# A change to a kernel

A Trainium2 kernel in Tile for eight cores. Each change is traced through the code before it is run; then its result is given, and at the end why.

## The inputs

From the reference program:

~~~python
kernel_name = 'mk_recurrent_d2_jaxref_r8_622134'
~~~

The reference program's inputs, by name, type and shape, before any split over the cores:

~~~text
L0_attn_x: bfloat16 [16, 256, 256]
L0_attn_nu_log: bfloat16 [32]
L0_attn_theta_log: bfloat16 [32]
L0_attn_B_re: bfloat16 [32, 256]
L0_attn_B_im: bfloat16 [32, 256]
L0_attn_C_re: bfloat16 [256, 32]
L0_attn_C_im: bfloat16 [256, 32]
L0_attn_D: bfloat16 [256]
L0_ffn_proj1: bfloat16 [1024, 256]
L0_ffn_proj1_bias: bfloat16 [1024]
L0_ffn_proj2: bfloat16 [256, 1024]
L0_ffn_proj2_bias: bfloat16 [256]
L0_ffn_gate_w: bfloat16 [256, 8]
L1_attn_Wq: bfloat16 [256, 3072]
L1_attn_Wkv_a: bfloat16 [256, 128]
L1_attn_kv_norm_w: bfloat16 [64]
L1_attn_Wkv_b: bfloat16 [64, 4096]
L1_attn_Wo: bfloat16 [2048, 256]
L1_ffn_base_w: bfloat16 [256, 256]
L1_ffn_base_b: bfloat16 [256]
L1_ffn_router_w: bfloat16 [8, 256]
L1_ffn_router_b: bfloat16 [8]
L1_ffn_lora_A: bfloat16 [8, 256, 16]
L1_ffn_lora_B: bfloat16 [8, 16, 256]
~~~

## The kernel

This version passes the check below.

~~~python
import ml_dtypes
import numpy as np
import concourse.bass as bass
import concourse.tile as tile
from concourse import mybir
from concourse.libnrt import PhysicalAddress
from concourse.replica_groups import get_dma_mask_from_physical, logical_to_physical_core_id
F32 = mybir.dt.float32
BF = mybir.dt.bfloat16
ACT = mybir.ActivationFunctionType
ALU = mybir.AluOpType
AX = mybir.AxisListType
MUL, ADD, SUB = ALU.mult, ALU.add, ALU.subtract
PI = float(np.pi)
SCALE = float(1.0 / np.sqrt(192.0))
MAGIC = 12582912.0
C1 = 6.28125
C2 = float(2 * np.pi - 6.28125)
CORES = ("core_a", "core_b", "hbm")
GROUP = [list(range(8))]
def input_shard_spec():
    return {
        "L0_attn_x": (CORES, None, None),
        "L1_attn_Wq": (None, CORES),
        "L1_attn_Wkv_b": (None, CORES),
        "L1_attn_Wo": (CORES, None),
    }
class _InOrder:
    def __init__(self, tc, engine):
        self.tc, self.engine, self.on = tc, engine, False
    def __getattr__(self, name):
        emit = getattr(self.engine, name)
        def call(*args, **kwargs):
            ins = emit(*args, **kwargs)
            if self.on:
                self.tc.keep_in_program_order(ins)
            return ins
        return call
def _consts():
    bf = ml_dtypes.bfloat16
    ident = np.eye(128, dtype=np.float32)
    src = np.array([0] * 32 + [1] * 32 + [0] * 32 + [1] * 32)
    dst = np.array([0] * 32 + [1] * 32 + [1] * 32 + [0] * 32)
    lane = np.arange(128) % 32
    dup = ((src[:, None] == dst[None, :]) & (lane[:, None] == lane[None, :])).astype(np.float32)
    one = np.zeros((128, 128), dtype=np.float32)
    one[0] = 1.0
    freqs = 1.0 / 10000.0 ** (np.arange(0, 64, 2, dtype=np.float32) / np.float32(64.0))
    t = np.arange(256, dtype=np.float32)
    ang = (t[:, None] * freqs[None, :].astype(np.float32)).astype(np.float64)
    cos, sin = np.cos(ang), np.sin(ang)
    cosT = np.concatenate([cos.T] * 4, axis=0)
    sinT = np.concatenate([sin.T, -sin.T] * 2, axis=0)
    first = np.concatenate([ident, dup, one], axis=1).astype(bf)
    trig = np.concatenate([cosT, sinT], axis=1).astype(bf)
    tok = np.stack([np.concatenate([cos, cos], 1), np.concatenate([sin, sin], 1)], axis=1)
    tok = tok.reshape(2, 128, 2, 64).transpose(1, 2, 0, 3).reshape(128, 256).astype(np.float32)
    return first, trig, tok
def kernel(tc, ins, outs):
    nc = tc.nc
    out = outs[0]
    first_np, trig_np, tok_np = _consts()
    first_d = nc.inline_tensor(first_np, name="cfirst")
    trig_d = nc.inline_tensor(trig_np, name="ctrig")
    tok_d = nc.inline_tensor(tok_np, name="ctok")
    V, S, G, T = (_InOrder(tc, e) for e in (nc.vector, nc.scalar, nc.gpsimd, nc.tensor))
    with (
        tc.tile_pool(name="w", bufs=1) as w,
        tc.tile_pool(name="wk", bufs=2) as wk,
        tc.tile_pool(name="ps", bufs=2, space=bass.MemoryType.PSUM) as ps,
    ):
        def sb(shape, dt, name):
            return w.tile(shape, dt, name=name)
        def pa(shape, dt=F32, name="pa"):
            return ps.tile(list(shape), dt, name=name, tag="a", bufs=4)
        def pS(shape, dt=F32, name="pS"):
            return ps.tile(list(shape), dt, name=name, tag="S", bufs=2)
        x = sb([128, 4, 256], BF, "x")
        xv = ins["L0_attn_x"][:].rearrange("b (t p) d -> p (b t) d", p=128)
        cb = sb([128, 384], BF, "cb")
        ident, dup, one = cb[:, 0:128], cb[:, 128:256], cb[:, 256:384]
        vec = sb([10, 128], BF, "vec")
        dummy = sb([128, 1], F32, "dummy")
        V.memset(dummy[:], 0.0)
        heat = sb([128, 512], BF, "heat")
        V.memset(heat[:], 0.0)
        ph = pS((128, 2, 512))
        def warm(n, pin=True):
            for i in range(n):
                ins = T.matmul(ph[:, i % 2, :], heat[:, 0:128], heat[:], start=True, stop=True)
                if pin:
                    tc.keep_in_program_order(ins)
        warm(7, False)
        vec2 = sb([2, 32], BF, "vec2")
        nc.sync.dma_start(x[:, 0:2], xv[:, 0:2])
        nc.scalar.dma_start(cb[:], first_d[:])
        nc.sync.dma_start(vec2[0:1, :], ins["L0_attn_theta_log"][:].unsqueeze(0))
        nc.scalar.dma_start(vec2[1:2, :], ins["L0_attn_nu_log"][:].unsqueeze(0))
        nc.sync.dma_start(x[:, 2:4], xv[:, 2:4])
        S.activation(dummy[:], dummy[:], ACT.Exp)
        p1 = sb([128, 8, 256], BF, "p1")
        nc.sync.dma_start(p1[:], ins["L0_ffn_proj1"][:].rearrange("(t p) e -> p t e", p=128))
        G.dma_start(vec[0:8, :], ins["L0_ffn_proj1_bias"][:].rearrange("(t p) -> t p", p=128))
        G.dma_start(vec[8:10, :], ins["L0_attn_D"][:].rearrange("(t p) -> t p", p=128))
        bb = sb([64, 256], BF, "bb")
        nc.scalar.dma_start(bb[0:32, :], ins["L0_attn_B_re"][:])
        nc.scalar.dma_start(bb[32:64, :], ins["L0_attn_B_im"][:])
        wqs = sb([128, 2, 384], BF, "wqs")
        nc.sync.dma_start(wqs[:], ins["L1_attn_Wq"][:].rearrange("(t p) e -> p t e", p=128))
        kvb = sb([64, 512], BF, "kvb")
        nc.sync.dma_start(kvb[:], ins["L1_attn_Wkv_b"][:])
        wos = sb([128, 2, 256], BF, "wos")
        nc.sync.dma_start(wos[:], ins["L1_attn_Wo"][:].rearrange("(h p) e -> p h e", p=128))
        p2 = sb([128, 2, 1024], BF, "p2")
        nc.sync.dma_start(p2[:], ins["L0_ffn_proj2"][:].rearrange("(t p) h -> p t h", p=128))
        cc = sb([128, 2, 64], BF, "cc")
        nc.sync.dma_start(cc[:, :, 0:32], ins["L0_attn_C_re"][:].rearrange("(t p) n -> p t n", p=128))
        nc.sync.dma_start(cc[:, :, 32:64], ins["L0_attn_C_im"][:].rearrange("(t p) n -> p t n", p=128))
        rows = sb([128, 520], BF, "rows")
        tt = sb([128, 256], F32, "tt")
        G.iota(tt[:], [[1, 256]], base=0, channel_multiplier=0, allow_small_or_imprecise_dtypes=True)
        G.memset(rows[:], 0.0)
        nc.sync.dma_start(rows[0:1, 0:256], ins["L0_ffn_proj2_bias"][:].unsqueeze(0))
        wkva = sb([128, 2, 128], BF, "wkva")
        nc.sync.dma_start(wkva[:], ins["L1_attn_Wkv_a"][:].rearrange("(t p) e -> p t e", p=128))
        tg = sb([128, 2, 256], BF, "tg")
        nc.sync.dma_start(tg[:].rearrange("p c t -> p (c t)"), trig_d[:])
        tok = sb([128, 2, 2, 64], F32, "tok")
        nc.sync.dma_start(tok[:].rearrange("p c t n -> p (c t n)"), tok_d[:])
        kvw = sb([128, 64], BF, "kvw")
        nc.sync.dma_start(kvw[:], ins["L1_attn_kv_norm_w"][:].partition_broadcast(128))
        bw = sb([128, 2, 256], BF, "bw")
        nc.sync.dma_start(bw[:], ins["L1_ffn_base_w"][:].rearrange("(t p) e -> p t e", p=128))
        rw = sb([8, 256], BF, "rw")
        nc.sync.dma_start(rw[:], ins["L1_ffn_router_w"][:])
        nc.sync.dma_start(rows[0:1, 256:512], ins["L1_ffn_base_b"][:].unsqueeze(0))
        nc.sync.dma_start(rows[0:1, 512:520], ins["L1_ffn_router_b"][:].unsqueeze(0))
        la = sb([128, 2, 8, 16], BF, "la")
        for k in range(2):
            nc.sync.dma_start(la[:, k], ins["L1_ffn_lora_A"][:, k * 128:(k + 1) * 128, :].rearrange("e p r -> p e r"))
        lb = sb([128, 256], BF, "lb")
        nc.sync.dma_start(lb[:], ins["L1_ffn_lora_B"][:].rearrange("e r d -> (e r) d"))
        nhalf = sb([128, 2], F32, "nhalf")
        V.memset(nhalf[:], -0.5)
        half = sb([128, 1], F32, "half")
        V.memset(half[:], 0.5)
        off = sb([128, 1], F32, "off")
        V.memset(off[0:64], 0.25)
        V.memset(off[64:128], 0.0)
        sgn = sb([128, 1], F32, "sgn")
        V.memset(sgn[0:96], 1.0)
        V.memset(sgn[96:128], -1.0)
        def transpose_batch(src, dst, nm):
            p = pa([128, 2, 256], BF, nm)
            for k in range(2):
                for i in range(2):
                    T.transpose(p[:, k, i * 128:(i + 1) * 128], src[:, i, k * 128:(k + 1) * 128], ident)
            V.tensor_copy(dst[:], p[:])
        xnT = [sb([128, 2, 256], BF, f"xnT{b}") for b in range(2)]
        p1T = sb([128, 2, 1024], BF, "p1T")
        vT = sb([128, 10], F32, "vT")
        tn = sb([128, 2], F32, "tn")
        vb = sb([128, 8], F32, "vb")
        sm = sb([128, 8], F32, "sm")
        rn = sb([128, 4], F32, "rn")
        trig1 = sb([128, 256], F32, "trig1")
        trig2 = sb([128, 256], F32, "trig2")
        trn = sb([128, 256], F32, "trn")
        rt = sb([128, 256], F32, "rt")
        bT = sb([128, 2, 128], BF, "bT")
        p2T = sb([128, 8, 256], BF, "p2T")
        ccx = sb([128, 2, 128], BF, "ccx")
        cT = sb([128, 256], BF, "cT")
        dD = sb([128, 2, 128], BF, "dD")
        pay = sb([128, 3, 256], BF, "pay")
        wt = sb([128, 8, 768], BF, "wt")
        wka = sb([128, 2, 128], BF, "wka")
        l0n = {}
        xns = [wk.tile([128, 2, 256], BF, name="xn") for b in range(2)]
        for b in range(2):
            l0n[b] = [wk.tile([128, 2, n], F32, name=nm) for nm, n in (("l0st", 6), ("l0mv", 2), ("l0rs", 1))]
        def l0_bn(b, i):
            V.bn_stats(l0n[b][0][:, i, :], x[:, 2 * b + i, :])
        def l0_aggr(b, i):
            V.bn_aggr(l0n[b][1][:, i, :], l0n[b][0][:, i, :])
        def l0_rstd(b):
            st, mv, rs = l0n[b]
            V.tensor_scalar(rs[:, :, 0], mv[:, :, 1], 1e-5, None, ADD)
            G.tensor_tensor(rs[:, :, 0], rs[:, :, 0], nhalf[:], ALU.pow)
        def l0_apply(b, i):
            st, mv, rs = l0n[b]
            V.tensor_scalar(xns[b][:, i, :], x[:, 2 * b + i, :], mv[:, i, 0:1], rs[:, i, 0:1], SUB, MUL)
        def l0_xt(b):
            transpose_batch(xns[b], xnT[b], "xnTp")
        def p1_transpose(k):
            p = pa((128, 1024), BF)
            for h in range(8):
                T.transpose(p[:, h * 128:(h + 1) * 128], p1[:, h, k * 128:(k + 1) * 128], ident)
            if k:
                V.tensor_copy(p1T[:, k, :], p[:])
            else:
                S.copy(p1T[:, k, :], p[:])
        def vec_columns():
            vp = pa((128, 10), BF)
            T.transpose(vp[:], vec[:], ident[0:10, 0:10])
            V.tensor_copy(vT[:], vp[:])
        def gelu_bias():
            V.scalar_tensor_tensor(vb[:], trig2[:, 0:8], 0.0, vT[:, 0:8], MUL, ADD)
        def phase_load():
            vr = sb([2, 4, 32], BF, "vr")
            V.tensor_copy(vr[:], vec2[:].unsqueeze(1).to_broadcast([2, 4, 32]))
            vp = pS((128, 2), BF)
            T.transpose(vp[:], vr[:].rearrange("p a n -> p (a n)"), ident[0:2, 0:2])
            V.tensor_copy(tn[:], vp[:])
            S.activation(sm[:, 3:4], tn[:, 0:1], ACT.Exp)
            S.activation(sm[:, 0:1], tn[:, 1:2], ACT.Exp)
        def phase_step(n):
            if n == 0:
                V.tensor_scalar(rn[:, 0:1], sm[:, 3:4], 1.0 / (2 * PI), None, MUL)
                V.tensor_scalar(sm[:, 1:2], sm[:, 0:1], 1.0, None, ADD)
                S.activation(sm[:, 2:3], sm[:, 1:2], ACT.Exp, scale=-1.0)
                S.activation(dummy[:], sm[:, 2:3], ACT.Sin)
            elif n == 1:
                V.tensor_scalar(rn[:, 1:2], rn[:, 0:1], MAGIC, MAGIC, ADD, SUB)
            elif n == 2:
                V.scalar_tensor_tensor(rn[:, 2:3], rn[:, 1:2], -C1, sm[:, 3:4], MUL, ADD)
            elif n == 3:
                V.scalar_tensor_tensor(rn[:, 3:4], rn[:, 1:2], -C2, rn[:, 2:3], MUL, ADD)
            elif n == 4:
                V.tensor_scalar(sm[:, 4:5], rn[:, 3:4], 1.0 / (2 * PI), None, MUL)
            elif n == 5:
                V.tensor_scalar(trig2[:], tt[:], sm[:, 4:5], off[:], MUL, ADD)
            elif n == 6:
                V.tensor_scalar(trn[:], trig2[:], MAGIC, MAGIC, ADD, SUB)
            else:
                V.tensor_tensor(trig2[:], trig2[:], trn[:], SUB)
                S.activation(trig2[:], trig2[:], ACT.Sin, scale=6.283185)
                S.activation(dummy[:], trig2[:, 0:1], ACT.Gelu)
        def decay_small():
            V.tensor_tensor(sm[:, 5:6], sm[:, 2:3], sm[:, 2:3], MUL)
            V.tensor_scalar(sm[:, 5:6], sm[:, 5:6], -1.0, 1.0, MUL, ADD)
            V.tensor_scalar(sm[:, 5:6], sm[:, 5:6], 0.0, None, ALU.max)
            G.tensor_tensor(sm[:, 5:6], sm[:, 5:6], half[:], ALU.pow)
            G.tensor_scalar(rt[:], tt[:], 0.0, sm[:, 2:3], MUL, ADD)
        def decay_big():
            V.tensor_tensor(sm[:, 6:7], sm[:, 5:6], sgn[:], MUL)
            V.tensor_scalar(trig1[:], trig2[:], sm[:, 6:7], None, MUL)
        def b_transpose():
            p = pa((128, 2, 64), BF)
            for k in range(2):
                T.transpose(p[:, k, :], bb[:, k * 128:(k + 1) * 128], ident[0:64, 0:64])
            V.tensor_copy(bT[:, :, 0:64], p[:])
            V.tensor_copy(bT[:, :, 64:96], p[:, :, 32:64])
            V.tensor_copy(bT[:, :, 96:128], p[:, :, 0:32])
        def p2_transpose(e):
            p = pa((128, 8, 128), BF)
            for h in range(8):
                T.transpose(p[:, h, :], p2[:, e, h * 128:(h + 1) * 128], ident)
            V.tensor_copy(p2T[:, :, e * 128:(e + 1) * 128], p[:])
        def c_transpose():
            G.tensor_copy(ccx[:, :, 0:32], cc[:, :, 0:32])
            G.tensor_scalar(ccx[:, :, 32:64], cc[:, :, 32:64], -1.0, None, MUL)
            G.tensor_scalar(ccx[:, :, 64:96], cc[:, :, 0:32], -1.0, None, MUL)
            G.tensor_scalar(ccx[:, :, 96:128], cc[:, :, 32:64], -1.0, None, MUL)
            p = pa((128, 256), BF)
            for k in range(2):
                T.transpose(p[:, k * 128:(k + 1) * 128], ccx[:, k, :], ident)
            V.tensor_scalar(cT[:], p[:], 0.5, None, MUL)
            for k in range(2):
                G.tensor_scalar(dD[:, k, :], ident, vT[:, 8 + k:9 + k], 0.5, MUL, MUL)
        fold = sb([128, 768], BF, "fold")
        def fold_weights():
            for k in range(2):
                G.tensor_copy(pay[:, 1, k * 128:(k + 1) * 128].rearrange("p (h j i) -> p h j i", h=2, j=2),
                              wqs[:, k, :].rearrange("p (h x) -> p h x", h=2)[:, :, 128:192].rearrange("p h (i j) -> p h j i", j=2))
            p = pa((128, 768), BF)
            for hh in range(2):
                for k in range(2):
                    T.transpose(p[:, hh * 256 + k * 128:hh * 256 + (k + 1) * 128], wqs[:, k, hh * 192:hh * 192 + 128], ident)
            for j in range(4):
                T.transpose(p[:, 512 + j * 64:576 + j * 64], kvb[:, j * 128:(j + 1) * 128], ident[0:64, 0:64])
            V.tensor_copy(fold[:], p[:])
        def fold_send():
            p = pa((128, 2, 256))
            for k in range(2):
                for hh in range(2):
                    T.matmul(p[:, 0, k * 128 + hh * 64:k * 128 + hh * 64 + 64], fold[:, hh * 256 + k * 128:hh * 256 + (k + 1) * 128],
                             fold[:, 512 + 2 * hh * 64:576 + 2 * hh * 64], start=True, stop=True)
            for hh in range(2):
                T.matmul(p[hh * 64:hh * 64 + 64, 1, :], fold[:, 576 + 2 * hh * 64:640 + 2 * hh * 64], wos[:, hh, :], start=True, stop=True)
            l0n["pay"] = p
        def pay_send():
            V.tensor_copy(pay[:, 0:3:2, :], l0n["pay"][:])
            with tc.collective(replica_groups=GROUP, shared_outs=[wt[:]], sems=1) as cx0:
                inc = cx0.remote_dma_broadcast_einops(wt[:], pay[:].rearrange("p a c -> p (a c)"), remote_sem=cx0.sems[0], repeat="R p f -> S p R f")
                cx0.wait_inc(cx0.sems[0], inc, acquire=[wt[:]])
        def l1_wka():
            G.tensor_scalar(kvw8[:], kvw[:], 8.0, None, MUL)
            G.tensor_copy(wka[:, :, 0:64], wkva[:, :, 0:64])
            G.tensor_copy(wka[:, :, 64:128].rearrange("p k (j i) -> p k j i", j=2), wkva[:, :, 64:128].rearrange("p k (i j) -> p k j i", j=2))
        def half_silu(fs):
            ts = [wk.tile([128, 256], F32, name="glt", bufs=4) for f in fs]
            us = [wk.tile([128, 256], F32, name="glu", bufs=6) for f in fs]
            for t, f in zip(ts, fs):
                S.activation(t[:], f, ACT.Tanh, scale=0.5)
            for t, u, f in zip(ts, us, fs):
                V.scalar_tensor_tensor(u[:], t[:], 1.0, f, ADD, MUL)
            return us
        x1 = sb([128, 4, 256], F32, "x1")
        every = [[sb([128, 8, 512], BF, "every0")], [sb([128, 8, 256], BF, f"every1{n}") for n in range(2)]]
        hTs, vvs, xmT, xlT, pps, xms = {}, {}, {}, {}, {}, {}
        def l0_hidden(b, h2):
            if h2 == 0:
                hTs[b] = wk.tile([128, 8, 256], BF, name="hT")
            hT = hTs[b]
            p = pa((128, 2, 256))
            for j in range(2):
                h = 2 * h2 + j
                for k in range(2):
                    T.matmul(p[:, j, :], p1T[:, k, h * 128:(h + 1) * 128], xnT[b][:, k, :], start=k == 0, stop=k == 1)
            for j in range(2):
                h = 2 * h2 + j
                S.activation(hT[:, h, :], p[:, j, :], ACT.Gelu, bias=vb[:, h:h + 1])
        def l0_scan(b):
            pu = pS((128, 2, 512))
            for k in range(2):
                T.matmul(pu[:, 0, 0:256], bT[:, k, :], xnT[b][:, k, :], start=k == 0, stop=k == 1)
            uu = wk.tile([128, 256], BF, name="uu")
            V.tensor_tensor(uu[:], pu[:, 0, 0:256], trig1[:], MUL)
            pps[b] = (pu, uu)
        def l0_scan2(b):
            pu, uu = pps[b]
            T.matmul(pu[:, 1, 0:256], dup, uu[:], start=True, stop=True)
            gg = wk.tile([128, 256], F32, name="gg")
            V.tensor_tensor_scan(gg[:], rt[:], pu[:, 1, 0:256], 0.0, MUL, ADD)
            vv = wk.tile([128, 256], BF, name="vv")
            l0n["gg", b] = gg
            vvs[b] = vv
        def l0_scan3(b):
            V.tensor_tensor(vvs[b][:], l0n["gg", b][:], trig2[:], MUL)
        def l0_out(b, j):
            pps[b, j] = pa((128, 512))
            pp, hT, vv = pps[b, j], hTs[b], vvs[b]
            ts = slice(j * 128, (j + 1) * 128)
            f = pp[:, 0:256]
            y = pp[:, 256:512]
            T.matmul(f, one, rows[:, 0:256], start=True, stop=False)
            for h in range(8):
                T.matmul(f, hT[:, h, ts], p2T[:, h, :], start=False, stop=h == 7)
            T.matmul(y, vv[:, ts], cT[:], start=True, stop=False)
            for k in range(2):
                T.matmul(y[:, k * 128:(k + 1) * 128], xnT[b][:, k, ts], dD[:, k, :], start=False, stop=k == 1)
        def l0_tail(b):
            xms[b] = [wk.tile([128, 2, 256], BF, name="xm"), wk.tile([128, 2, 256], F32, name="xf"), wk.tile([128, 2, 256], BF, name="xl"),
                      wk.tile([128, 2, 6], F32, name="l1st"), wk.tile([128, 2, 2], F32, name="l1mv"), wk.tile([128, 2, 2], F32, name="l1rs"),
                      [wk.tile([128, 256], F32, name="glu", bufs=6) for j in range(2)]]
        def tail_step(b, *steps):
            xm, xf, xl, st, mv, rs, us = xms[b]
            for n, j in steps:
                i = 2 * b + j
                u, f, y = us[j], pps[b, j][:, 0:256], pps[b, j][:, 256:512]
                if n == 9:
                    l0n["t", j] = wk.tile([128, 256], F32, name="glt", bufs=4)
                    S.activation(l0n["t", j][:], f, ACT.Tanh, scale=0.5)
                elif n == 0:
                    t = l0n["t", j]
                    V.scalar_tensor_tensor(u[:], t[:], 1.0, f, ADD, MUL)
                elif n == 1:
                    V.tensor_tensor(u[:], u[:], y, MUL)
                elif n == 2:
                    V.tensor_tensor(x1[:, i, :], u[:], x[:, i, :], ADD)
                elif n == 3:
                    V.bn_stats(st[:, j, :], x1[:, i, :])
                elif n == 4:
                    V.bn_aggr(mv[:, j, :], st[:, j, :])
                elif n == 5:
                    V.tensor_scalar(rs[:, j, 0:1], mv[:, j, 1:2], 1e-5, None, ADD)
                    G.tensor_tensor(rs[:, j, 0:1], rs[:, j, 0:1], nhalf[:, 0:1], ALU.pow)
                elif n == 6:
                    V.tensor_scalar(xm[:, j, :], x1[:, i, :], mv[:, j, 0:1], rs[:, j, 0:1], SUB, MUL)
                elif n == 7:
                    V.tensor_scalar(rs[:, :, 0], mv[:, :, 1], 1e-5, None, ADD)
                    G.tensor_tensor(rs[:, :, 0], rs[:, :, 0], nhalf[:], ALU.pow)
                else:
                    V.scalar_tensor_tensor(rs[:, j, 1:2], mv[:, j, 0:1], -1.0, rs[:, j, 0:1], MUL, MUL)
        def l0_xl(b):
            xm, xf, xl, st, mv, rs, us = xms[b]
            for j in range(2):
                i = 2 * b + j
                if b:
                    V.tensor_scalar(xf[:, j, :], x1[:, i, :], rs[:, j, 0:1], rs[:, j, 1:2], MUL, ADD)
                else:
                    S.activation(xf[:, j, :], x1[:, i, :], ACT.Identity, bias=rs[:, j, 1:2], scale=rs[:, j, 0:1])
                G.tensor_tensor(xl[:, j, :], xf[:, j, :], xm[:, j, :], SUB)
            xlT[b] = xl
        def l0_xmt(b):
            xmT[b] = sb([128, 2, 256], BF, f"xmT{b}")
            transpose_batch(xms[b][0], xmT[b], "xmTp")
        def l1_weights():
            p = pa((128, 2, 264), BF)
            for k in range(2):
                for o in range(2):
                    T.transpose(p[:, k, o * 128:(o + 1) * 128], bw[:, o, k * 128:(k + 1) * 128], ident)
                T.transpose(p[:, k, 256:264], rw[:, k * 128:(k + 1) * 128], ident[0:8, 0:8])
            V.tensor_copy(bwT[:], p[:])
        bwT = sb([128, 2, 264], BF, "bwT")
        res = sb([128, 4, 256], BF, "res")
        c1 = sb([128, 4, 65], BF, "c1")
        V.memset(c1[:, :, 64:65], 1.0)
        ctxT = [sb([128, 8, 256], BF, f"ctxT{b}") for b in range(2)]
        rcs = sb([128, 2, 2, 16], F32, "rcs")
        kvw8 = sb([128, 64], BF, "kvw8")
        onec = sb([128, 1], BF, "onec")
        V.memset(onec[:], 1.0)
        mid = sb([128, 512], BF, "mid")
        kTs, kcs = {}, {}
        def l1_kv(b):
            xT = xmT[b]
            pk = pS((128, 2, 128)) if b == 0 else pa((128, 2, 128))
            for i in range(2):
                for k in range(2):
                    T.matmul(pk[:, i, :], xT[:, k, i * 128:(i + 1) * 128], wka[:, k, :], start=k == 0, stop=k == 1)
            sq = wk.tile([128, 64], F32, name="sq")
            ss = wk.tile([128, 2], F32, name="ss")
            for i in range(2):
                S.activation(sq[:], pk[:, i, 0:64], ACT.Square, accum_out=ss[:, i:i + 1])
            G.tensor_scalar(ss[:], ss[:], 64.0 * 1.1920928955078125e-07, None, ADD)
            G.tensor_tensor(ss[:], ss[:], nhalf[:], ALU.pow)
            kcs[b] = (pk, ss, wk.tile([128, 2, 160], BF, name="kr"))
        def l1_kr(b):
            pk, ss, kr = kcs[b]
            m1 = wk.tile([128, 2, 64], F32, name="m1")
            m2 = wk.tile([128, 2, 64], F32, name="m2")
            V.tensor_tensor(m1[:], pk[:, :, 64:128], tok[:, 0], MUL)
            V.tensor_tensor(m2[:], pk[:, :, 64:128], tok[:, 1], MUL)
            lo, hi = slice(0, 32), slice(32, 64)
            def rep(a, n):
                return a.unsqueeze(2).to_broadcast([128, 2, n, 32])
            G.tensor_tensor(kr[:].rearrange("p i (n c) -> p i n c", c=32)[:, :, 0:5:2], rep(m1[:, :, lo], 3), rep(m2[:, :, hi], 3), SUB)
            G.tensor_tensor(kr[:].rearrange("p i (n c) -> p i n c", c=32)[:, :, 1:4:2], rep(m1[:, :, hi], 2), rep(m2[:, :, lo], 2), ADD)
        def l1_c(b):
            pk, ss, kr = kcs[b]
            for i in range(2):
                V.scalar_tensor_tensor(c1[:, 2 * b + i, 0:64], pk[:, i, 0:64], ss[:, i:i + 1], kvw8[:], MUL, MUL)
        def l1_kt(b):
            kr = kcs[b][2]
            pkT = pa((128, 2, 256), BF)
            kT = wk.tile([128, 3, 256], BF, name="kT")
            for s in range(2):
                for i in range(2):
                    T.transpose(pkT[:, s, i * 128:(i + 1) * 128], kr[:, i, s * 32:s * 32 + 128], ident)
            (V.tensor_copy if b else S.copy)(kT[:, 1:3], pkT[:])
            pcT = pa((128, 256), BF)
            for i in range(2):
                c = c1[:, 2 * b + i, 0:64]
                for e in range(2):
                    T.transpose(pcT[e * 64:e * 64 + 64, i * 128:(i + 1) * 128], c, ident)
            S.copy(kT[:, 0], pcT[:])
            kTs[b] = kT
        qs, Ps, cxs = {}, {}, {}
        def l1_q(b, hf, g2, t2=None, late=False):
            xT = xmT[b]
            if g2 == 0:
                qs[b, hf] = wk.tile([128, 3, 4, 256], BF, name="q", bufs=3)
            q = qs[b, hf]
            pr = pa((128, 2, 256))
            for j in range(2):
                r = hf * 4 + g2 * 2 + j
                for k in range(2):
                    T.matmul(pr[:, j, :], wt[:, r, 256 + k * 128:384 + k * 128], xT[:, k, :], start=k == 0, stop=k == 1)
            pq = pa((128, 2, 256))
            for j in range(2):
                r = hf * 4 + g2 * 2 + j
                for k in range(2):
                    T.matmul(pq[:, j, :], wt[:, r, k * 128:128 + k * 128], xT[:, k, :], start=k == 0, stop=k == 1)
            gs = slice(g2 * 2, g2 * 2 + 2)
            rS = wk.tile([128, 2, 256], BF, name="rS", bufs=4)
            S.copy(rS[:], pr[:])
            if late or g2:
                S.copy(q[:, 0, gs, :], pq[:])
            else:
                V.tensor_copy(q[:, 0, gs, :], pq[:])
            def rope():
                (t2 or G).tensor_tensor(q[:, 2, gs, :], rS[:], tg[:, 1].unsqueeze(1).to_broadcast([128, 2, 256]), MUL)
                V.tensor_tensor(q[:, 1, gs, :], rS[:], tg[:, 0].unsqueeze(1).to_broadcast([128, 2, 256]), MUL)
            if late:
                return rope
            rope()
        def pexp(pt):
            P = wk.tile([128, 2, 512], BF, name="P", tag="P", bufs=8)
            S.activation(P[:], pt[:], ACT.Exp, scale=SCALE)
            return P
        def l1_s(b, hf, g2, late=False):
            q, kT = qs[b, hf], kTs[b]
            st = pS((128, 2, 512))
            na = 2 if g2 < 2 else 4
            for s in range(3):
                for e in range(2):
                    es = slice(e * 64, e * 64 + 64)
                    if g2 < 2:
                        T.matmul(st[:, e, :], kT[es, s, 0:128], q[es, s, 2 * g2:2 * g2 + 2, :].rearrange("p a t -> p (a t)"), start=s == 0, stop=s == 2)
                    else:
                        T.matmul(st[:, e, :].rearrange("p (a t) -> p a t", a=4), kT[es, s, 128:256], q[es, s, :, 128:256], start=s == 0, stop=s == 2)
            def rest():
                P = pexp(st)
                d = P[:].rearrange("p e (a t) -> p e a t", a=na)[:, :, :, 0:128]
                G.affine_select(d, d, [[0, 2], [0, na], [1, 128]], ALU.is_ge, 0.0, base=0, channel_multiplier=-1)
                Ps[b, hf, g2] = P
            if late:
                return rest
            rest()
        def l1_ctx(b, hf, qt):
            if (hf, qt) == (0, 0):
                cxs[b] = wk.tile([128, 2, 16, 64], BF, name="cx")
            cx = cxs[b]
            for g2 in range(2):
                P = Ps[b, hf, g2][:].rearrange("p e (a t) -> p e a t", a=2)
                P1v = Ps[b, hf, 2][:].rearrange("p e (a t) -> p e a t", a=4)
                po = pa((128, 4, 65))
                for j in range(2):
                    for e in range(2):
                        o = po[:, 2 * j + e, :]
                        T.matmul(o, P[:, e, j, qt * 128:(qt + 1) * 128], c1[:, 2 * b, :], start=True, stop=qt == 0)
                        if qt:
                            T.matmul(o, P1v[:, e, 2 * g2 + j, :], c1[:, 2 * b + 1, :], start=False, stop=True)
                h0 = hf * 8 + g2 * 4
                rc = rcs[:, b, qt, h0:h0 + 4].unsqueeze(2)
                V.reciprocal(rc, po[:, :, 64:65])
                V.tensor_tensor(cx[:, qt, h0:h0 + 4, :], po[:, :, 0:64], rc.to_broadcast([128, 4, 64]), MUL)
        def l1_ct(b, hf, qt):
            cx = cxs[b]
            pt = pa((128, 4, 128), BF)
            for j in range(4):
                T.transpose(pt[:, j, :], cx[:, qt, hf * 8 + 2 * j:hf * 8 + 2 * j + 2, :].rearrange("p h c -> p (h c)"), ident)
            (S.copy if b and (hf, qt) != (1, 1) else V.tensor_copy)(ctxT[b][:, hf * 4:hf * 4 + 4, qt * 128:(qt + 1) * 128], pt[:])
        gts, uus = {}, {}
        def l1_gates(b):
            xlt = wk.tile([128, 2, 256], BF, name="xlt")
            transpose_batch(xlT[b], xlt, "xlTp")
            gts[b] = xlt
        def l1_gates2(b):
            xT, xlt = xmT[b], gts[b]
            plog = pa((128, 2, 8))
            for i in range(2):
                ts = slice(i * 128, (i + 1) * 128)
                T.matmul(plog[:, i, :], one, rows[:, 512:520], start=True, stop=False)
                for k in range(2):
                    T.matmul(plog[:, i, :], xT[:, k, ts], bwT[:, k, 256:264], start=False, stop=False)
                    T.matmul(plog[:, i, :], xlt[:, k, ts], bwT[:, k, 256:264], start=False, stop=k == 1)
            lg = wk.tile([128, 2, 8], F32, name="lg")
            V.tensor_copy(lg[:], plog[:])
            t8 = wk.tile([128, 2, 8], F32, name="t8")
            sel = wk.tile([128, 2, 8], F32, name="sel")
            ex = wk.tile([128, 2, 8], F32, name="ex")
            for i in range(2):
                V.max(t8[:, i, :], lg[:, i, :])
            V.tensor_tensor(ex[:], lg[:], t8[:, :, 0:1].to_broadcast([128, 2, 8]), SUB)
            S.activation(ex[:], ex[:], ACT.Exp)
            V.memset(t8[:, :, 2:8], -3.0e38)
            for i in range(2):
                V.match_replace(sel[:, i, :], t8[:, i, :], lg[:, i, :], 3.0e38)
            V.tensor_scalar(sel[:], sel[:], 3.0e38, None, ALU.is_equal)
            V.tensor_tensor(ex[:], ex[:], sel[:], MUL)
            gs = wk.tile([128, 2], F32, name="gs")
            V.tensor_reduce(gs[:], ex[:], AX.X, ADD)
            V.reciprocal(gs[:], gs[:])
            gate = wk.tile([128, 2, 8, 16], BF, name="gate")
            for i in range(2):
                V.tensor_scalar(gate[:, i], ex[:, i, :].unsqueeze(2).to_broadcast([128, 8, 16]), gs[:, i:i + 1], 2.0, MUL, MUL)
            gts[b] = gate
        def l1_gates3(b):
            xT, gate = xmT[b], gts[b]
            pgx = pa((128, 2, 256))
            for i in range(2):
                T.matmul(pgx[:, 0, i * 128:(i + 1) * 128], gate[:, i].rearrange("p e r -> p (e r)"), ident, start=True, stop=True)
            for k in range(2):
                T.matmul(pgx[:, 1, :], la[:, k].rearrange("p e r -> p (e r)"), xT[:, k, :], start=k == 0, stop=k == 1)
            gx = wk.tile([128, 256], F32, name="gx")
            S.copy(gx[:], pgx[:, 0, :])
            V.tensor_tensor(mid[:, b * 256:(b + 1) * 256], pgx[:, 1, :], gx[:], MUL)
        def l1_gate_path(b):
            pf = pa((128, 2, 256))
            for j in range(2):
                f = pf[:, j, :]
                ts = slice((2 * b + j) * 128, (2 * b + j + 1) * 128)
                T.matmul(f, one, rows[:, 256:512], start=True, stop=False)
                for k in range(2):
                    T.matmul(f, xmT[b][:, k, j * 128:(j + 1) * 128], bwT[:, k, 0:256], start=False, stop=False)
                T.matmul(f, mid[:, ts], lb[:], start=False, stop=True)
            uus[b] = half_silu([pf[:, j, :] for j in range(2)])
        def l1_z(b, j, lo, hi):
            for h in range(lo, hi):
                T.matmul(pzs[b, j][:], ctxT[b][:, h, j * 128:(j + 1) * 128], wt[:, h, 512:768], start=h == 0, stop=h == 7)
        def l1_res(b, j):
            i = 2 * b + j
            v = wk.tile([128, 256], F32, name="glv", bufs=2)
            V.scalar_tensor_tensor(v[:], uus[b][j][:], 0.5, pzs[b, j][:], MUL, MUL)
            V.tensor_tensor(res[:, i, :], v[:], x1[:, i, :], ADD)
        def l1_finish(b, j, alloc=pa):
            pzs[b, j] = alloc((128, 256))
            l1_z(b, j, 0, 8)
            l1_res(b, j)
        pzs = {}
        ov = out[:].rearrange("(r b) (t p) d -> b r t p d", b=2, p=128)
        def routes(arm):
            chip = arm.logical - arm.logical % 8
            phys = [logical_to_physical_core_id(chip + r, arm.node_id_4, trn_type="TRN2") for r in range(8)]
            masks = [get_dma_mask_from_physical(p, phys[0]) for p in phys]
            return PhysicalAddress.from_phys(phys[0], node_id=arm.node_id_4), masks
        def send(cx, parts):
            for arm in tc.SwitchCoreId([mybir.EngineType.Pool], n=512):
                root, masks = routes(arm)
                r = arm.logical % 8
                for sem, dst, b, lo, hi in parts:
                    cx.remote_dma(dst[:, r], res[:, 2 * b + lo:2 * b + hi].rearrange("p t d -> p (t d)"), remote_sem=cx.sems[sem],
                                  pid=root.pnc, routing_id=root.rid, dma_engine_mask=masks[r])
                if r == 0:
                    for sem, dst, b, lo, hi in parts:
                        cx.wait_inc(cx.sems[sem], sum(m.bit_count() for m in masks), acquire=[dst[:]])
        def store(src, b, lo, hi):
            for t in range(lo, hi):
                for rh in range(2):
                    nc.sync.dma_start(ov[b, rh * 4:rh * 4 + 4, t].rearrange("r p d -> p r d"),
                                      src[:, rh * 4:rh * 4 + 4, (t - lo) * 256:(t - lo + 1) * 256])
        def unsafe_sums(src):
            mn = wk.tile([128, 2], F32, name="mn")
            ok = wk.tile([128, 2], BF, name="ok")
            V.tensor_reduce(mn[:, 0:1], src, AX.X, ALU.min)
            V.tensor_reduce(mn[:, 1:2], src, AX.X, ALU.max)
            V.tensor_scalar(mn[:, 0:1], mn[:, 0:1], 1e-30, None, ALU.is_gt)
            V.scalar_tensor_tensor(ok[:, 0:1], mn[:, 1:2], 1e20, mn[:, 0:1], ALU.is_lt, MUL)
            return ok
        def unsafe_flag(ok):
            pf = pa((1, 1))
            T.matmul(pf[:], ok[:, 0:1], onec[:], start=True, stop=True)
            flag = wk.tile([1, 1], mybir.dt.int32, name="flag")
            V.tensor_scalar(flag[:], pf[:], 128.0, None, ALU.is_lt)
            return flag
        def load_flag(flag):
            loads, vals = nc.values_load_multi_w_load_instructions(
                flag[:], min_val=0, max_val=1, skip_runtime_bounds_check_because="a comparison wrote 0 or 1")
            for ld in loads:
                tc.keep_in_program_order(ld)
            return vals[0]
        def safe_attention(b):
            kT, xT = kTs[b], xmT[b]
            with tc.For_i(0, 8, 1) as r:
                rr = bass.ds(r, 1)
                p = pS((128, 2, 256))
                for k in range(2):
                    T.matmul(p[:, 0, :], wt[:, rr, 256 + k * 128:384 + k * 128].rearrange("p a c -> p (a c)"), xT[:, k, :], start=k == 0, stop=k == 1)
                for k in range(2):
                    T.matmul(p[:, 1, :], wt[:, rr, k * 128:128 + k * 128].rearrange("p a c -> p (a c)"), xT[:, k, :], start=k == 0, stop=k == 1)
                rS = wk.tile([128, 256], BF, name="rSs", bufs=1)
                q = wk.tile([128, 3, 256], BF, name="qsafe", bufs=1)
                V.tensor_copy(rS[:], p[:, 0, :])
                V.tensor_copy(q[:, 0, :], p[:, 1, :])
                for s in range(2):
                    V.tensor_tensor(q[:, 1 + s, :], rS[:], tg[:, s], MUL)
                cx = wk.tile([128, 2, 2, 64], BF, name="cxs", bufs=1)
                for qt in range(2):
                    nk = 128 * (qt + 1)
                    for e in range(2):
                        es = slice(e * 64, e * 64 + 64)
                        p = pS((128, 256))
                        for s in range(3):
                            T.matmul(p[:, 0:nk], q[es, s, qt * 128:(qt + 1) * 128], kT[es, s, 0:nk], start=s == 0, stop=s == 2)
                        sc = wk.tile([128, 256], F32, name="sc", bufs=1)
                        V.tensor_copy(sc[:, 0:nk], p[:, 0:nk])
                        dg = sc[:, nk - 128:nk]
                        G.affine_select(dg, dg, [[-1, 128]], ALU.is_ge, -3.0e38, base=0, channel_multiplier=1)
                        mx = wk.tile([128, 1], F32, name="mx", bufs=1)
                        V.tensor_reduce(mx[:], sc[:, 0:nk], AX.X, ALU.max)
                        V.tensor_scalar(sc[:, 0:nk], sc[:, 0:nk], mx[:], None, SUB)
                        P = wk.tile([128, 256], BF, name="Ps", bufs=1)
                        S.activation(P[:, 0:nk], sc[:, 0:nk], ACT.Exp, scale=SCALE)
                        pt = pS((128, 256), BF)
                        for kb in range(qt + 1):
                            T.transpose(pt[:, kb * 128:(kb + 1) * 128], P[:, kb * 128:(kb + 1) * 128], ident)
                        PT = wk.tile([128, 256], BF, name="PT", bufs=1)
                        V.tensor_copy(PT[:, 0:nk], pt[:, 0:nk])
                        po = pS((128, 65))
                        for kb in range(qt + 1):
                            T.matmul(po[:], PT[:, kb * 128:(kb + 1) * 128], c1[:, 2 * b + kb, :], start=kb == 0, stop=kb == qt)
                        V.reciprocal(mx[:], po[:, 64:65])
                        V.tensor_scalar(cx[:, qt, e, :], po[:, 0:64], mx[:], None, MUL)
                    pt = pS((128, 128), BF)
                    T.transpose(pt[:], cx[:, qt].rearrange("p e c -> p (e c)"), ident)
                    V.tensor_copy(ctxT[b][:, rr, qt * 128:(qt + 1) * 128], pt[:].unsqueeze(1))
            for j in range(2):
                l1_finish(b, j, pS)
        def guarded(bad, b):
            with tc.If(load_flag(bad)):
                state = T.on, G.on, S.on, V.on
                T.on = G.on = S.on = V.on = False
                safe_attention(b)
                T.on, G.on, S.on, V.on = state
        V.on = G.on = True
        l0_bn(0, 0)
        l0_bn(0, 1)
        l0_aggr(0, 0)
        l0_aggr(0, 1)
        l0_rstd(0)
        phase_load()
        warm(3)
        l0_bn(1, 0)
        phase_step(0)
        l0_bn(1, 1)
        phase_step(1)
        l0_apply(0, 0)
        phase_step(2)
        l0_apply(0, 1)
        phase_step(3)
        l0_aggr(1, 0)
        phase_step(4)
        l0_aggr(1, 1)
        phase_step(5)
        l0_rstd(1)
        phase_step(6)
        l0_xt(0)
        phase_step(7)
        p1_transpose(0)
        p1_transpose(1)
        vec_columns()
        gelu_bias()
        l0_apply(1, 0)
        l0_apply(1, 1)
        l0_hidden(0, 0)
        b_transpose()
        decay_small()
        l0_hidden(0, 1)
        fold_weights()
        l0_xt(1)
        decay_big()
        l0_scan(0)
        l0_hidden(0, 2)
        p2_transpose(0)
        l0_scan2(0)
        l0_hidden(0, 3)
        p2_transpose(1)
        l0_scan3(0)
        T.on = True
        l0_hidden(1, 0)
        c_transpose()
        fold_send()
        pay_send()
        for e in every[0] + every[1]:
            G.memset(e[:], 0.0)
        l0_scan(1)
        l0_out(0, 0)
        l0_scan2(1)
        l0_hidden(1, 1)
        l0_tail(0)
        tail_step(0, (9, 0), (0, 0), (1, 0))
        l0_scan3(1)
        l0_out(0, 1)
        tail_step(0, (2, 0))
        l0_hidden(1, 2)
        l0_hidden(1, 3)
        tail_step(0, (9, 1), (0, 1), (3, 0), (1, 1), (4, 0), (2, 1), (5, 0), (3, 1), (4, 1), (5, 1), (6, 0), (6, 1), (8, 0), (8, 1))
        l1_wka()
        l0_out(1, 0)
        l0_out(1, 1)
        l0_tail(1)
        S.on = True
        tail_step(1, (9, 0))
        S.activation(dummy[:], l0n["t", 0][:, 0:1], ACT.Exp)
        tail_step(1, (9, 1), (0, 0))
        l0_xmt(0)
        l0_xl(0)
        tail_step(1, (1, 0), (0, 1), (2, 0))
        l1_kv(0)
        tail_step(1, (1, 1))
        l1_kr(0)
        rope = [l1_q(0, 0, 0, t2=V, late=True)]
        tail_step(1, (3, 0), (2, 1))
        l1_c(0)
        tail_step(1, (4, 0), (3, 1))
        rope.append(l1_q(0, 0, 1, late=True))
        rope[0]()
        tail_step(1, (4, 1), (7, 0))
        rope[1]()
        rope.append(l1_q(0, 1, 0, late=True))
        tail_step(1, (6, 0), (6, 1), (8, 0), (8, 1))
        l1_kt(0)
        rope.append(l1_q(0, 1, 1, t2=V, late=True))
        rope[2]()
        l1_s(0, 0, 0)
        l0_xmt(1)
        rope[3]()
        rest = l1_s(0, 0, 1, late=True)
        l1_kv(1)
        l1_kr(1)
        rest()
        l1_c(1)
        l1_s(0, 0, 2)
        l1_q(1, 0, 0, t2=V)
        l1_s(0, 1, 0)
        V.on = False
        l1_weights()
        l1_q(1, 0, 1)
        l1_s(0, 1, 1)
        l1_ctx(0, 0, 0)
        l1_s(0, 1, 2)
        l1_ctx(0, 0, 1)
        l1_kt(1)
        l1_q(1, 1, 0)
        l1_gates(0)
        l1_s(1, 0, 0)
        l1_gates2(0)
        l1_ct(0, 0, 0)
        l0_xl(1)
        l1_ct(0, 0, 1)
        l1_q(1, 1, 1)
        l1_s(1, 0, 1)
        l1_ctx(0, 1, 0)
        l1_ctx(0, 1, 1)
        l1_gates3(0)
        l1_gates(1)
        l1_s(1, 0, 2)
        with tc.collective(replica_groups=GROUP, shared_outs=[e[:] for b in range(2) for e in every[b]], sems=3) as cx1:
            l1_ct(0, 1, 0)
            l1_ct(0, 1, 1)
            l1_gate_path(0)
            ok = unsafe_sums(rcs[:, 0].rearrange("p q h -> p (q h)"))
            l1_gates2(1)
            l1_s(1, 1, 2)
            bad = unsafe_flag(ok)
            l1_finish(0, 0)
            l1_ctx(1, 0, 0)
            l1_s(1, 1, 0)
            l1_s(1, 1, 1)
            l1_finish(0, 1)
            guarded(bad, 0)
            send(cx1, [(0, every[0][0], 0, 0, 2)])
            store(every[0][0], 0, 0, 2)
            l1_ctx(1, 0, 1)
            l1_gates3(1)
            l1_ctx(1, 1, 0)
            l1_ct(1, 0, 0)
            l1_ctx(1, 1, 1)
            l1_ct(1, 0, 1)
            l1_gate_path(1)
            for j in range(2):
                pzs[1, j] = pS((128, 256))
                l1_z(1, j, 0, 4)
            V.on = True
            l1_ct(1, 1, 0)
            l1_ct(1, 1, 1)
            ok = unsafe_sums(rcs[:, 1].rearrange("p q h -> p (q h)"))
            l1_z(1, 0, 4, 8)
            l1_res(1, 0)
            bad = unsafe_flag(ok)
            l1_z(1, 1, 4, 8)
            l1_res(1, 1)
            guarded(bad, 1)
            send(cx1, [(1 + n, every[1][n], 1, n, n + 1) for n in range(2)])
            for n in range(2):
                store(every[1][n], 1, n, n + 1)
~~~

## The check

Each version is built for the chip and then run in the instruction-level simulator with its race detector on. The run must end, and the outputs must be finite and agree with the reference within bounds. A version can fail by a data race, a semaphore race, a deadlock, NaN or inf, wrong values, a read of memory that it has not written, or a refusal by the build. The simulator fills memory that was never written with NaN and refuses most reads of bytes that still belong to an earlier tile. Tile gives a tile its slot at its first write; tiles of one tag take their slots in the order in which the code first writes them, while other ready work may be reordered; a deadlock over slots is found when the kernel is built.

## Change 1, to the kernel above

~~~diff
--- before.py
+++ after.py
@@ -744,8 +744,6 @@
         c_transpose()
         fold_send()
         pay_send()
-        for e in every[0] + every[1]:
-            G.memset(e[:], 0.0)
         l0_scan(1)
         l0_out(0, 0)
         l0_scan2(1)
~~~

### Trace

1. The diff has one hunk.
   - It removes `for e in every[0] + every[1]: G.memset(e[:], 0.0)`, which stood after `pay_send()` and before `l0_scan(1)`.
   - Buffers touched: `every0`, `[128, 8, 512]` BF, and `every10` and `every11`, each `[128, 8, 256]` BF, all in pool `w` with `bufs=1` and a name each.
   - No PSUM bank, semaphore, shape or index is altered. Three Pool instructions go.

2. Space and slots. The three tiles stay declared, at 8192, 4096 and 4096 bytes per partition, so the total does not change. Does the missing first write leave a tile without a slot? The later `tc.collective(... shared_outs=[e[:] for b in range(2) for e in every[b]], sems=3)` names them as outputs. `wt` takes the same route in `cx0`: `shared_outs=[wt[:]]` with no memset before it. On the writing side, `wait_inc(..., acquire=[dst[:]])` is a write that the build can see. Nothing printed points to a refusal.

3. Neighbours on Pool. `G.on` is True there, so the memsets were in program order between the Pool work of `c_transpose`, the collective of `pay_send` and the later `G.tensor_tensor(..., ALU.pow)` of `tail_step(0, (5, 0))`. The removed instructions wrote only the `every` tiles. No Pool neighbour reads those tiles, and no explicit wait was attached to the memsets. The remaining in-order chain is a subsequence of the old one, so it adds no cycle.

4. Does the removal expose a race between remote writes and a local access? Before the change, the memset was the only local write that had to precede a remote arrival. With it gone, the first access to the bytes on the root is the remote write. The first local reads there are the `store` DMAs, and they follow `wait_inc(cx.sems[sem], sum(m.bit_count() for m in masks), acquire=[dst[:]])`. Ordering on core 0 therefore closes with that line.

5. Who writes `every` on each core? In `send`, `routes(arm)` takes `phys[0]` as the root, and every arm passes `pid=root.pnc, routing_id=root.rid`.
   - Arm r=0 writes `dst[:, 0]` on core 0.
   - Arm r=3 writes `dst[:, 3]`, also on core 0.
   - Arm r=7 writes `dst[:, 7]`, again on core 0.

   After all eight arms, core 0 holds rows 0 to 7 of `every0`: 8 rows of 512 columns, from `res[:, 0:2]`. The two `every1` tiles fill the same way with 256 columns each, from `res[:, 2:3]` and `res[:, 3:4]`. No arm targets cores 1 to 7, so the `every` tiles on those cores receive no remote byte.

6. Who reads `every` on cores 1 to 7? The wait stands under `if r == 0:`, but `store(every[0][0], 0, 0, 2)` stands outside `SwitchCoreId` and has no core condition. On core 3, for t=0 and rh=0, `nc.sync.dma_start(ov[0, 0:4, 0]..., src[:, 0:4, 0:256])` reads rows 0 to 3. The trips (0,1), (1,0) and (1,1) read the rest. The two `store(every[1][n], 1, n, n + 1)` calls read all of the other tiles. Every byte is read.

7. Does any other write under those names reach these bytes first? `every` occurs in its declaration, in the collective's `shared_outs`, in `send` and in `store`. `guarded` and `safe_attention` write `ctxT`, `res` and temporaries only. Naming a tile in `shared_outs` shows no write of values. The removed memset was thus the only writer on seven of the eight cores, and it gave the zeros they stored. Now those DMAs carry the never-written fill, which is NaN, into `out` on cores 1 to 7.

8. Could that fill be harmless because only core 0's `out` is compared? In the passing version cores 1 to 7 stored zeros, so their values cannot all be held to the reference. The check, however, asks for finite outputs and rejects NaN met on the way, and the DMA sources themselves are NaN. The memset had no other use in the printed code than keeping those stores finite. How the harness treats the other cores' `out` is not printed, which leaves some doubt.

9. Weighing. Slots, Pool order and root ordering close. The missing writer on cores 1 to 7 is certain on every schedule, first met at the `store` of `every0`. The fill is NaN, and these bytes belong to the live tile rather than an earlier one, so the forecast is NaN in the store and in `out`. Classing it as a read of unwritten memory is the near alternative.

Verdict before the run: it produces NaN or inf (chance of passing: 10 in 100).

### Result

The version read memory that it had not written, or went out of bounds.

~~~text
concourse.bass_interp.WorkerFailure: Worker process crashed during simulation: 2 (exit code 1), 5 (exit code 1)
Worker 2 raised RuntimeError: Attempt to read data for sbuf tensor every0_207 (id: 63) accessed memory that's uninitialized
(The other workers' errors are in this exception's `raised`, and on stderr.)
~~~

## Trying a fix

Steps 5 to 7 already found this. The message names `every0_207` as uninitialized on worker 2 and lists worker 5 as crashed too, two of the seven cores that no arm of `send` targets, while the unconditional `store(every[0][0], 0, 0, 2)` reads that tile there; the removed `G.memset` had been its only writer.

~~~diff
--- before.py
+++ after.py
@@ -609,13 +609,8 @@
             return PhysicalAddress.from_phys(phys[0], node_id=arm.node_id_4), masks
         def send(cx, parts):
-            for arm in tc.SwitchCoreId([mybir.EngineType.Pool], n=512):
-                root, masks = routes(arm)
-                r = arm.logical % 8
-                for sem, dst, b, lo, hi in parts:
-                    cx.remote_dma(dst[:, r], res[:, 2 * b + lo:2 * b + hi].rearrange("p t d -> p (t d)"), remote_sem=cx.sems[sem],
-                                  pid=root.pnc, routing_id=root.rid, dma_engine_mask=masks[r])
-                if r == 0:
-                    for sem, dst, b, lo, hi in parts:
-                        cx.wait_inc(cx.sems[sem], sum(m.bit_count() for m in masks), acquire=[dst[:]])
+            for sem, dst, b, lo, hi in parts:
+                inc = cx.remote_dma_broadcast_einops(dst[:], res[:, 2 * b + lo:2 * b + hi].rearrange("p t d -> p (t d)"),
+                                                     remote_sem=cx.sems[sem], repeat="R p f -> S p R f")
+                cx.wait_inc(cx.sems[sem], inc, acquire=[dst[:]])
         def store(src, b, lo, hi):
             for t in range(lo, hi):
~~~

Each core now pushes its `res` slice into row R of every core's tile, so all 8 rows are written before the acquired `store` reads them, without a memset. The call copies the form of `pay_send`, with rows of 512 or 256 columns. Three semaphores still serve one tile each, and no tile is added. The new risks are more remote traffic, three broadcasts in one collective and a changed Pool schedule without the switch. These seem moderate. Chance of passing: 80 in 100.

The patched version passed the check.

The run confirms that the broadcast supplies every row of the `every` tiles on all eight cores before `store` reads them; it was not run on a chip. The patch cures the fault and keeps the memsets out. It gives up the gather to core 0 alone: seven more cores now receive the rows and their stores wait for them, and `routes` stays unused. The three broadcasts were tested only together.

## Why change 1 failed

The deciding rule is the check's: a read of unwritten memory is refused. `wait_inc` stands only under `if r == 0:`; it declares a count and writes no data, and the join merely pads the other arms up to it. In the passing kernel the memset protected the stores on cores 1 to 7 with zeros.

A chip would copy leftover bytes into `out` on cores 1 to 7 while core 0's result stays intact. The passing kernel stored zeros there and still agreed with the reference, so likely only the checker objects (not run on a chip).

The trace in hindsight. The mechanism in the trace was right, but the forecast was not: it named NaN, and the simulator refused the read itself.

Steps 5 to 7 decided it, except for the end of step 7. "Now those DMAs carry the never-written fill, which is NaN, into `out`" is false: the read was stopped first. Step 9 is false in "so the forecast is NaN in the store and in `out`"; the place, "first met at the `store` of `every0`", was right, and the kind was its "near alternative".

Step 8's doubt about the other cores' `out` rested on an unprinted harness; the result settles that the read alone fails the version. The patched version leaves that doubt open, since it fills `out` on every core with gathered rows.

To carry over. When a zero-fill of a gather destination is removed, check for each core whether it receives the remote writes and whether its reads of that buffer are confined to the receiving core; where nothing else writes the buffer, an unconditional store on non-root cores reads never-written memory, which this simulator refuses before any NaN reaches an output.
